# Moving the second attention block's output-bias add on the residual into the DVE's attention output loop

A Trainium2 kernel in raw Bass, reviewed for correctness before it was run.

## The reference

~~~python
import numpy as np
import jax
import jax.numpy as jnp
def _softmax(x, axis=-1):
    return jax.nn.softmax(x, axis=axis)
def _gelu(x):
    return jax.nn.gelu(x, approximate=True)
def _silu(x):
    return jax.nn.silu(x)
def _sigmoid(x):
    return jax.nn.sigmoid(x)
def _layernorm(x, axis=-1, eps=1e-05):
    m = jnp.mean(x, axis=axis, keepdims=True)
    v = jnp.var(x, axis=axis, keepdims=True)
    return (x - m) / jnp.sqrt(v + eps)
def _scatter_add(tgt, idx, src, axis=0):
    return tgt.at[idx].add(src)
def _segment_sum(src, seg, n):
    return jax.ops.segment_sum(src, seg, n)
kernel_name = 'mk_vit_tower_postln_d2_tok_img1024_r4_68bce4'
def setup_inputs(seed: int=0):
    np.random.seed(seed)
    _w = jnp.asarray
    def _rec_inputs():
        import jax
        import jax.numpy as jnp
        _rk = jax.random.key(seed)
        x = -4.65018e-05 + 0.999886 * jax.random.normal(jax.random.fold_in(_rk, 1), (16, 3, 96, 96), jnp.float32)
        return x
    x = _rec_inputs()
    def _L0_tok_setup():
        import jax, jax.numpy as jnp
        import numpy as np
        P = 16
        key = jax.random.key(seed)
        k1, k2, k3 = jax.random.split(key, 3)
        B, C, H, W_ = (64, 3, 128, 128)
        D = 256
        x = jax.random.normal(k1, (B, C, H, W_), dtype=jnp.float32)
        W = jax.random.normal(k2, (C * P * P, D), dtype=jnp.float32) * (1.0 / np.sqrt(C * P * P))
        b = jax.random.normal(k3, (D,), dtype=jnp.float32) * 0.01
        return {'x': x, 'W': W, 'b': b}
    _L0_tok_all = _L0_tok_setup()
    _L0_tok_in = {k: v for k, v in _L0_tok_all.items() if k in ('W', 'b')}
    del _L0_tok_all
    def _L0_attn_setup():
        import jax, jax.numpy as jnp
        import numpy as np
        import math
        NUM_BUCKETS = 32
        MAX_DISTANCE = 128
        HEADS = 16
        D_MODEL = 256
        def _relative_position_bucket(rel_pos, num_buckets=NUM_BUCKETS, max_distance=MAX_DISTANCE):
            n = jnp.maximum(-rel_pos, 0)
            max_exact = num_buckets // 2
            is_small = n < max_exact
            val_large = max_exact + (jnp.log(jnp.maximum(n, 1).astype(jnp.float32) / max_exact) / math.log(max_distance / max_exact) * (num_buckets - max_exact)).astype(jnp.int32)
            val_large = jnp.minimum(val_large, num_buckets - 1)
            return jnp.where(is_small, n, val_large)
        key = jax.random.key(seed)
        ks = jax.random.split(key, 7)
        d = D_MODEL
        s = 1.0 / math.sqrt(d)
        x = jax.random.normal(ks[0], (2, 512, d), dtype=jnp.float32)
        Wq = jax.random.normal(ks[1], (d, d), dtype=jnp.float32) * s
        Wk = jax.random.normal(ks[2], (d, d), dtype=jnp.float32) * s
        Wv = jax.random.normal(ks[3], (d, d), dtype=jnp.float32) * s
        Wo = jax.random.normal(ks[4], (d, d), dtype=jnp.float32) * s
        bo = jnp.zeros((d,), dtype=jnp.float32)
        rel_emb = jax.random.normal(ks[5], (NUM_BUCKETS, HEADS), dtype=jnp.float32) * 0.02
        return {'x': x, 'Wq': Wq, 'Wk': Wk, 'Wv': Wv, 'Wo': Wo, 'bo': bo, 'rel_emb': rel_emb}
    _L0_attn_all = _L0_attn_setup()
    _L0_attn_in = {k: v for k, v in _L0_attn_all.items() if k in ('Wq', 'Wk', 'Wv', 'Wo', 'bo', 'rel_emb')}
    del _L0_attn_all
    def _L0_ffn_setup():
        import jax, jax.numpy as jnp
        import numpy as np
        D = 256
        I = 128
        E = 32
        K = 4
        T = 2 * 512
        C = 2 * T * K // E
        key = jax.random.key(seed)
        ks = jax.random.split(key, 9)
        bf = jnp.bfloat16
        std = 0.02
        x = jax.random.normal(ks[0], (2, 512, D), dtype=jnp.float32).astype(bf)
        gate_w = (std * jax.random.normal(ks[1], (E, D), dtype=jnp.float32)).astype(bf)
        bias = jnp.zeros((E,), jnp.float32)
        W1 = (std * jax.random.normal(ks[2], (E, D, I), dtype=jnp.float32)).astype(bf)
        W3 = (std * jax.random.normal(ks[3], (E, D, I), dtype=jnp.float32)).astype(bf)
        W2 = (std * jax.random.normal(ks[4], (E, I, D), dtype=jnp.float32)).astype(bf)
        sw1 = (std * jax.random.normal(ks[5], (I, D), dtype=jnp.float32)).astype(bf)
        sw3 = (std * jax.random.normal(ks[6], (I, D), dtype=jnp.float32)).astype(bf)
        sw2 = (std * jax.random.normal(ks[7], (D, I), dtype=jnp.float32)).astype(bf)
        return {'x': x, 'gate_w': gate_w, 'bias': bias, 'W1': W1, 'W3': W3, 'W2': W2, 'sw1': sw1, 'sw3': sw3, 'sw2': sw2}
    _L0_ffn_all = _L0_ffn_setup()
    _L0_ffn_in = {k: v for k, v in _L0_ffn_all.items() if k in ('gate_w', 'bias', 'W1', 'W3', 'W2', 'sw1', 'sw3', 'sw2')}
    del _L0_ffn_all
    def _L1_attn_setup():
        import jax, jax.numpy as jnp
        import numpy as np
        B, C, D_MODEL, N_HEADS = (2, 512, 256, 16)
        def rotary_matrix(context_length: int, d: int) -> jnp.ndarray:
            half = d // 2
            i = jnp.arange(half, dtype=jnp.float32)
            theta = 10000.0 ** (-2.0 * (i - 1.0) / d)
            m = jnp.arange(context_length, dtype=jnp.float32)
            ang = m[:, None] * theta
            c, s = (jnp.cos(ang), jnp.sin(ang))
            ev = 2 * jnp.arange(half)
            od = ev + 1
            R = jnp.zeros((context_length, d, d), jnp.float32)
            R = R.at[:, ev, ev].set(c)
            R = R.at[:, ev, od].set(-s)
            R = R.at[:, od, ev].set(s)
            R = R.at[:, od, od].set(c)
            return R
        key = jax.random.key(seed)
        k1, k2, k3, k4 = jax.random.split(key, 4)
        x = jax.random.normal(k1, (B, C, D_MODEL), dtype=jnp.float32)
        w_qkv = jax.random.normal(k2, (3 * D_MODEL, D_MODEL), dtype=jnp.float32) * 0.02
        w_out = jax.random.normal(k3, (D_MODEL, D_MODEL), dtype=jnp.float32) * 0.02
        b_out = jax.random.normal(k4, (D_MODEL,), dtype=jnp.float32) * 0.02
        return {'x': x, 'w_qkv': w_qkv, 'w_out': w_out, 'b_out': b_out}
    _L1_attn_all = _L1_attn_setup()
    _L1_attn_in = {k: v for k, v in _L1_attn_all.items() if k in ('w_qkv', 'w_out', 'b_out')}
    del _L1_attn_all
    def _L1_ffn_setup():
        import jax, jax.numpy as jnp
        import numpy as np
        T, Z, D_DIM = (8, 512, 256)
        N_EXP, P_SLOT, H = (64, 32, 256)
        LN_EPS = 1e-05
        key = jax.random.key(seed)
        k = jax.random.split(key, 5)
        s = 0.02
        return {'x': jax.random.normal(k[0], (T, Z, D_DIM), dtype=jnp.float32), 'phi_w': jax.random.normal(k[1], (N_EXP * P_SLOT, D_DIM), dtype=jnp.float32) * s, 'phi_b': jax.random.normal(k[2], (N_EXP * P_SLOT,), dtype=jnp.float32) * s, 'expert_w': jax.random.normal(k[3], (N_EXP, D_DIM, H), dtype=jnp.float32) * s, 'expert_b': jax.random.normal(k[4], (N_EXP, H), dtype=jnp.float32) * s}
    _L1_ffn_all = _L1_ffn_setup()
    _L1_ffn_in = {k: v for k, v in _L1_ffn_all.items() if k in ('phi_w', 'phi_b', 'expert_w', 'expert_b')}
    del _L1_ffn_all
    return {'x': x, 'L0_tok_W': _L0_tok_in['W'], 'L0_tok_b': _L0_tok_in['b'], 'L0_attn_Wq': _L0_attn_in['Wq'], 'L0_attn_Wk': _L0_attn_in['Wk'], 'L0_attn_Wv': _L0_attn_in['Wv'], 'L0_attn_Wo': _L0_attn_in['Wo'], 'L0_attn_bo': _L0_attn_in['bo'], 'L0_attn_rel_emb': _L0_attn_in['rel_emb'], 'L0_ffn_gate_w': _L0_ffn_in['gate_w'], 'L0_ffn_bias': _L0_ffn_in['bias'], 'L0_ffn_W1': _L0_ffn_in['W1'], 'L0_ffn_W3': _L0_ffn_in['W3'], 'L0_ffn_W2': _L0_ffn_in['W2'], 'L0_ffn_sw1': _L0_ffn_in['sw1'], 'L0_ffn_sw3': _L0_ffn_in['sw3'], 'L0_ffn_sw2': _L0_ffn_in['sw2'], 'L1_attn_w_qkv': _L1_attn_in['w_qkv'], 'L1_attn_w_out': _L1_attn_in['w_out'], 'L1_attn_b_out': _L1_attn_in['b_out'], 'L1_ffn_phi_w': _L1_ffn_in['phi_w'], 'L1_ffn_phi_b': _L1_ffn_in['phi_b'], 'L1_ffn_expert_w': _L1_ffn_in['expert_w'], 'L1_ffn_expert_b': _L1_ffn_in['expert_b']}
def reference(x, L0_tok_W, L0_tok_b, L0_attn_Wq, L0_attn_Wk, L0_attn_Wv, L0_attn_Wo, L0_attn_bo, L0_attn_rel_emb, L0_ffn_gate_w, L0_ffn_bias, L0_ffn_W1, L0_ffn_W3, L0_ffn_W2, L0_ffn_sw1, L0_ffn_sw3, L0_ffn_sw2, L1_attn_w_qkv, L1_attn_w_out, L1_attn_b_out, L1_ffn_phi_w, L1_ffn_phi_b, L1_ffn_expert_w, L1_ffn_expert_b):
    import jax
    import jax.numpy as jnp
    def _L0_tok_ref(x, W, b):
        import jax, jax.numpy as jnp
        import numpy as np
        P = 16
        B, C, H, W_ = x.shape
        nh, nw = (H // P, W_ // P)
        patches = x.reshape(B, C, nh, P, nw, P)
        patches = patches.transpose(0, 2, 4, 1, 3, 5)
        patches = patches.reshape(B, nh * nw, C * P * P)
        return jnp.einsum('bnk,kd->bnd', patches, W) + b
    def _L0_attn_ref(x, Wq, Wk, Wv, Wo, bo, rel_emb):
        import jax, jax.numpy as jnp
        import numpy as np
        import math
        NUM_BUCKETS = 32
        MAX_DISTANCE = 128
        HEADS = 16
        D_MODEL = 256
        def _relative_position_bucket(rel_pos, num_buckets=NUM_BUCKETS, max_distance=MAX_DISTANCE):
            n = jnp.maximum(-rel_pos, 0)
            max_exact = num_buckets // 2
            is_small = n < max_exact
            val_large = max_exact + (jnp.log(jnp.maximum(n, 1).astype(jnp.float32) / max_exact) / math.log(max_distance / max_exact) * (num_buckets - max_exact)).astype(jnp.int32)
            val_large = jnp.minimum(val_large, num_buckets - 1)
            return jnp.where(is_small, n, val_large)
        b, n, d = x.shape
        h = HEADS
        dh = d // h
        scale = dh ** (-0.5)
        q = (x @ Wq).reshape(b, n, h, dh).transpose(0, 2, 1, 3)
        k = (x @ Wk).reshape(b, n, h, dh).transpose(0, 2, 1, 3)
        v = (x @ Wv).reshape(b, n, h, dh).transpose(0, 2, 1, 3)
        sim = jnp.einsum('bhid,bhjd->bhij', q, k) * scale
        pos = jnp.arange(n, dtype=jnp.int32)
        rel_pos = pos[None, :] - pos[:, None]
        buckets = _relative_position_bucket(rel_pos)
        bias = rel_emb[buckets]
        sim = sim + jnp.transpose(bias, (2, 0, 1))[None]
        mask_value = -jnp.finfo(sim.dtype).max
        causal_mask = jnp.triu(jnp.ones((n, n), dtype=bool), k=1)
        sim = jnp.where(causal_mask[None, None], mask_value, sim)
        attn = jax.nn.softmax(sim, axis=-1)
        out = jnp.einsum('bhij,bhjd->bhid', attn, v)
        out = out.transpose(0, 2, 1, 3).reshape(b, n, d)
        return out @ Wo + bo
    def _L0_ffn_ref(x, gate_w, bias, W1, W3, W2, sw1, sw3, sw2):
        import jax, jax.numpy as jnp
        import numpy as np
        D = 256
        I = 128
        E = 32
        K = 4
        T = 2 * 512
        C = 2 * T * K // E
        X = x.reshape(-1, D)
        logits = (X @ gate_w.T).astype(jnp.float32)
        scores = jax.nn.sigmoid(logits)
        _, idx = jax.lax.top_k(scores + bias[None, :], K)
        w = jnp.take_along_axis(scores, idx, axis=-1)
        w = w / jnp.clip(jnp.sum(w, axis=-1, keepdims=True), 1e-12, None)
        w = w.astype(x.dtype)
        eid = idx.reshape(-1)
        onehot = (eid[:, None] == jnp.arange(E)[None, :]).astype(jnp.int32)
        pos = jnp.take_along_axis(jnp.cumsum(onehot, axis=0) - 1, eid[:, None], axis=1)[:, 0]
        valid = pos < C
        posc = jnp.minimum(pos, C - 1)
        Xrep = jnp.repeat(X, K, axis=0)
        xe = jnp.zeros((E, C, D), x.dtype).at[eid, posc].add(jnp.where(valid[:, None], Xrep, jnp.zeros((), x.dtype)))
        h = jax.nn.silu(jnp.einsum('ecd,edi->eci', xe, W1)) * jnp.einsum('ecd,edi->eci', xe, W3)
        ye = jnp.einsum('eci,eid->ecd', h, W2)
        gflat = jnp.where(valid, w.reshape(-1), jnp.zeros((), x.dtype))
        yrows = ye[eid, posc] * gflat[:, None]
        out = yrows.reshape(-1, K, D).sum(axis=1)
        out = out + jax.nn.silu(X @ sw1.T) * (X @ sw3.T) @ sw2.T
        return out.reshape(x.shape)
    def _L1_attn_ref(x, w_qkv, w_out, b_out):
        import jax, jax.numpy as jnp
        import numpy as np
        B, C, D_MODEL, N_HEADS = (2, 512, 256, 16)
        def rotary_matrix(context_length: int, d: int) -> jnp.ndarray:
            half = d // 2
            i = jnp.arange(half, dtype=jnp.float32)
            theta = 10000.0 ** (-2.0 * (i - 1.0) / d)
            m = jnp.arange(context_length, dtype=jnp.float32)
            ang = m[:, None] * theta
            c, s = (jnp.cos(ang), jnp.sin(ang))
            ev = 2 * jnp.arange(half)
            od = ev + 1
            R = jnp.zeros((context_length, d, d), jnp.float32)
            R = R.at[:, ev, ev].set(c)
            R = R.at[:, ev, od].set(-s)
            R = R.at[:, od, ev].set(s)
            R = R.at[:, od, od].set(c)
            return R
        b, c, d = x.shape
        h = N_HEADS
        dh = d // h
        qkv = x @ w_qkv.T
        q, k, v = jnp.split(qkv, 3, axis=-1)
        q = q.reshape(b, c, h, dh).transpose(0, 2, 1, 3)
        k = k.reshape(b, c, h, dh).transpose(0, 2, 1, 3)
        v = v.reshape(b, c, h, dh).transpose(0, 2, 1, 3)
        R = rotary_matrix(c, dh)
        q_rot = jnp.einsum('bhci,cij->bhcj', q, R)
        k_rot = jnp.einsum('bhci,cij->bhcj', k, R)
        scale = jnp.sqrt(jnp.float32(dh))
        attn_num = jnp.exp(jnp.einsum('bhqd,bhkd->bhqk', q_rot, k_rot) / scale)
        attn_den = jnp.exp(jnp.einsum('bhqd,bhkd->bhqk', q, k) / scale)
        attn_den = jnp.sum(attn_den, axis=-1, keepdims=True)
        attn = attn_num / attn_den
        causal = jnp.tril(jnp.ones((c, c), jnp.float32))[None, None]
        attn = jnp.where(causal == 0, 0.0, attn)
        y = jnp.einsum('bhqk,bhkd->bhqd', attn, v)
        y = y.transpose(0, 2, 1, 3).reshape(b, c, d)
        return y @ w_out.T + b_out
    def _L1_ffn_ref(x, phi_w, phi_b, expert_w, expert_b):
        import jax, jax.numpy as jnp
        import numpy as np
        T, Z, D_DIM = (8, 512, 256)
        N_EXP, P_SLOT, H = (64, 32, 256)
        LN_EPS = 1e-05
        t, z, d = x.shape
        n = expert_w.shape[0]
        p = phi_w.shape[0] // n
        logits = (jnp.einsum('tzd,ed->tze', x, phi_w) + phi_b).reshape(t, z, n, p)
        D = jax.nn.softmax(logits, axis=3)
        C = jax.nn.softmax(logits, axis=2)
        X_tilde = jnp.einsum('tznp,tzd->npd', D, x)
        X_tilde = jnp.clip(X_tilde, -33000.0, 65000.0)
        mu = jnp.mean(X_tilde, axis=-1, keepdims=True)
        var = jnp.mean(jnp.square(X_tilde - mu), axis=-1, keepdims=True)
        X_tilde = (X_tilde - mu) * jax.lax.rsqrt(var + LN_EPS)
        X_tilde = jnp.tanh(X_tilde)
        Y_tilde = jnp.einsum('npd,ndH->npH', X_tilde, expert_w) + expert_b[:, None, :]
        Y = jnp.einsum('tznp,npH->tzH', C, Y_tilde)
        return Y
    h = _L0_tok_ref(x, L0_tok_W, L0_tok_b)
    h = _layernorm(h + _L0_attn_ref(h, L0_attn_Wq, L0_attn_Wk, L0_attn_Wv, L0_attn_Wo, L0_attn_bo, L0_attn_rel_emb), axis=-1)
    h = _layernorm(h + _L0_ffn_ref(h, L0_ffn_gate_w, L0_ffn_bias, L0_ffn_W1, L0_ffn_W3, L0_ffn_W2, L0_ffn_sw1, L0_ffn_sw3, L0_ffn_sw2), axis=-1)
    h = _layernorm(h + _L1_attn_ref(h, L1_attn_w_qkv, L1_attn_w_out, L1_attn_b_out), axis=-1)
    h = _layernorm(h + _L1_ffn_ref(h, L1_ffn_phi_w, L1_ffn_phi_b, L1_ffn_expert_w, L1_ffn_expert_b), axis=-1)
    return h
_drawn_inputs = setup_inputs
def setup_inputs(seed=0):
    import zlib
    import numpy as np
    out = dict(_drawn_inputs(seed))
    spreads = {'L0_attn_bo': (0.0, 0.1), 'L0_ffn_bias': (0.0, 0.8)}
    factors = {'L0_attn_rel_emb': 8.0,
     'L0_ffn_gate_w': 8.0,
     'L0_ffn_W1': 8.0,
     'L0_ffn_W3': 8.0,
     'L0_ffn_W2': 8.0,
     'L0_ffn_sw1': 5.369,
     'L0_ffn_sw3': 5.194,
     'L0_ffn_sw2': 5.195,
     'L1_ffn_phi_b': 25.664}
    for name, (base, spread) in spreads.items():
        noise = np.random.default_rng([zlib.crc32(name.encode()), seed]).standard_normal(out[name].shape)
        drawn = base * np.exp(spread * noise) if base else spread * noise
        out[name] = jnp.asarray(drawn.astype(out[name].dtype))
    for name, factor in factors.items():
        out[name] = (out[name] * factor).astype(out[name].dtype)
    return out
~~~

## The kernel before

This version passed the check below.

Parts that the change does not touch are left out, as marked.

~~~python
from contextlib import ExitStack
import concourse.bass as bass
from concourse import mybir
ALU = mybir.AluOpType
ACT = mybir.ActivationFunctionType
AX = mybir.AxisListType
F32 = mybir.dt.float32
F16 = mybir.dt.float16
BF16 = mybir.dt.bfloat16
U32 = mybir.dt.uint32
I32 = mybir.dt.int32
P = 128
NIMG, SEQ = 16, 36
TOK = NIMG * SEQ
D = 256
KD = D // P
TILES = -(-TOK // P)
TPAD = TILES * P
LAST = TOK - (TILES - 1) * P
HEADS, DH = 16, 16
HH = HEADS // KD
GROUP = NIMG // 2
GT = GROUP * SEQ
SLOT = 64
PAIRS = NIMG // 2
PATCH_K = 768 // P
NEXP, TOPK, CAP = 32, 4, 256
CHUNKS = [(0, 256), (256, TOK - 256)]
SE, SP = 64, 32
NP_ = SE * SP
NPT = NP_ // P
HALF = NP_ // 2
PAIRS_OF_SLOTS = NPT // 2
EPS = 1e-5
TURNED = ((0, 2 * P), (2 * P, TPAD))
SCALE = DH ** -0.5
MOE_W = 2 * KD * P + D
MOE_CHUNK = 3
PARTS = 6
MOE_LAG = 6
GATE_LAG = 3
TURN_AT = 6
BIAS_FIRST = 6
PHI_FIRST = 36
UNITS = 2 * (NEXP + 1)
EW_SLOTS = 32
C_SCALE = 1024.0
W_SCALE = 256.0
SPLIT = ((0, 0), (0, 1), (1, 0))
EW_DMA = 2
BUCKETS = 32
CF = {}
CB = {}
# ... lines 54 to 58 left out
CF_W = _at
# ... lines 60 to 63 left out
CB_W = _at + _at % 2
# ... lines 65 to 75 left out
def build(nc, a, out):
    ctx = ExitStack()
    with ctx:
        def sb(name, shape, dt=F32):
            return ctx.enter_context(nc.sbuf_tensor("sb_" + name, shape, dt))
        def sem(name):
            return ctx.enter_context(nc.semaphore(name))
        bank = [ctx.enter_context(nc.psum_tensor(f"bank{i}", [P, 512], F32)) for i in range(8)]
# ... lines 84 to 89 left out
        tokb = sb("tokb", [P, KD])
        attn_b = sb("attn_b", [P, D])
        route_b = sb("route_b", [P, NEXP])
        relp = sb("relp", [96, HEADS], BF16)
# ... lines 94 to 124 left out
        BD = carve(0, 4, GROUP, HH, SEQ)
# ... lines 126 to 135 left out
        PT = carve(at, 2, HEADS // 2, 2, SEQ); at += 2 * HEADS * SEQ
# ... lines 137 to 159 left out
        L = carve(at, TILES, NP_); at += TILES * NP_
        Eb = carve(at, 3, HALF)
        Dp = carve(at + 3 * HALF, 3 * HALF).bitcast(F16).rearrange("p (b j n) -> p b j n", b=3, j=2)
        CT = carve(at, 2 * NPT * P).bitcast(F16).rearrange("p (b j n t) -> p b j n t", b=2, j=2, n=NPT)
# ... lines 164 to 172 left out
        AW_SLOTS, PHI_SLOTS, BIAS_SLOTS = 6, NP_ // D, NP_ // (2 * KD * D)
        PARTS_AT = 8
        UPPER_AT = PARTS_AT + PHI_SLOTS
# ... lines 176 to 182 left out
        PHI_E = PARTS_AT - BIAS_SLOTS
        UPPER_E = PHI_E + PHI_SLOTS
        AW_E = UPPER_E + EW_SLOTS - UPPER_AT
        PARTS_E = AW_E + AW_SLOTS
        AGAIN = PARTS_E + BIAS_SLOTS + PHI_SLOTS
# ... lines 188 to 195 left out
        gT_dram = nc.dram_tensor("gT_scratch", [NEXP, TOK], F32, kind="Internal").ap()
        S = {}
        def s(name):
            if name not in S:
                S[name] = sem(name)
            return S[name]
        for n in ("ld_bo1 ld_const ld_attn0 ld_attn1 ld_phi ld_phib ld_gate ld_out "
                  "dve_chain").split():
            s(n)
# ... lines 205 to 229 left out
        def _(sp):
# ... lines 231 to 235 left out
            sp.dma_start(tokb[:, :], a["tok_b"]).then_inc(s("ld_const"), 16)
            sp.dma_start(attn_b[:, :], a["bo0"].partition_broadcast(P)).then_inc(s("ld_const"), 16)
            sp.dma_start(route_b[:, :], a["route_b"].partition_broadcast(P)).then_inc(s("ld_const"), 16)
            sp.dma_start(relf[:, 0, :], a["rel_emb"]).then_inc(s("ld_const"), 16)
# ... lines 240 to 277 left out
            sp.wait_ge(s("w2_used"), UNITS)
            sp.dma_start(attn_b[:, :], a["bo1"].partition_broadcast(P)).then_inc(s("ld_bo1"), 16)
            load_experts(UPPER_E, AW_E - 4)
            sp.wait_ge(s("rope_ok"), 8)
# ... lines 282 to 639 left out
        def _(act):
            A = nc.scalar.activation
# ... lines 642 to 850 left out
        def _(dve):
            V = nc.vector
            ch = Chain(dve, s("dve_chain"))
            link = ch.link
            def layernorm(signal, counts, groups, k_last):
                for b0, b1 in groups:
                    for b in range(b0, b1):
                        dve.wait_ge(s(signal), counts[b])
                        w, k = (2, P) if b < 2 else (1, k_last)
                        link(V.tensor_tensor(
                            h[0:k, 2 * b:2 * b + w, :], bank[b][0:k, 0:w * D].rearrange("p (t d) -> p t d", t=w),
                            h[0:k, 2 * b:2 * b + w, :], ALU.add))
                        for t in range(2 * b, 2 * b + w):
                            m = V.bn_stats(stats[:, t, :], h[:, t, :])
# ... lines 865 to 867 left out
            def normed(t0, t1, signal):
# ... lines 869 to 871 left out
                roots[0] += 1
                V.tensor_scalar(ln[:, 0, t0:t1], mv[:, t0:t1, 1], EPS, None, ALU.add).then_inc(s("var_ok"), 1)
                dve.wait_ge(s("std_ok"), roots[0])
                link(V.reciprocal(ln[:, 2, t0:t1], ln[:, 1, t0:t1]))
# ... lines 876 to 879 left out
            def turned(n):
                for i, (c0, c1) in enumerate(TURNED):
                    dve.wait_ge(s("lnT_mm"), 2 * n - 1 + i)
                    V.tensor_copy(hT[:, 1, c0:c1], bank[4 + 2 * i][:, 0:c1 - c0]).then_inc(s("lnT_sb"), 1)
            high_count = [0]
            def low_rows():
                for i, (c0, c1) in enumerate(TURNED):
                    for dh in range(KD):
                        high_count[0] += 1
                        dve.wait_ge(s("xhi_ok"), high_count[0])
                        V.tensor_tensor(xlo[:, dh, c0:c1], bank[3 + 2 * i + dh][:, 0:c1 - c0], xhi[:, dh, c0:c1],
                                        ALU.subtract).then_inc(s("lnT_sb"), 1)
            def newton_step(t0, t1):
                v, y, x = ln[:, 0, t0:t1], ln[:, 2, t0:t1], ln[:, 3, t0:t1]
                link(V.tensor_tensor(x, y, y, ALU.mult))
                link(V.scalar_tensor_tensor(x, x, -0.5, v, ALU.mult, ALU.mult))
                link(V.scalar_tensor_tensor(y, x, 1.5, y, ALU.add, ALU.mult))
            def values_evac(b, im, signal, first=0):
                v = bank[first + b][64 * im:64 * im + 64, :].rearrange("p (j h a d) -> p j h a d", j=2, a=2, d=DH)
                for par in range(2):
                    to = Vbd[64 * par:64 * par + 64, 4 * b:4 * b + 4].rearrange("p (j i) h d -> p j i h d", i=2)
                    m = V.tensor_copy(to[:, :, im, :, DH * par:DH * par + DH], v[:, :, :, par, :])
                m.then_inc(s(signal), 1)
            def expand(to, src):
                return V.tensor_tensor(to, src.unsqueeze(2).broadcast_to([P, GROUP, HH, SEQ]),
                                       c["head"].unsqueeze(1).unsqueeze(3).broadcast_to([P, GROUP, HH, SEQ]),
                                       ALU.mult)
            V.memset(spare[:, :], 1.0).then_inc(s("spare_ok"), 1)
            V.memset(hT[:, :, TOK:TPAD], 0.0).then_inc(s("hT_zero"), 1)
            dve.wait_ge(s("ld_const"), 96)
            link(V.tensor_copy(relp[0:32, :], relf[:, 0, :]))
            link(V.tensor_tensor(relf[:, 1, :], relf[:, 0, :], relp[0:32, :], ALU.subtract))
            link(V.tensor_copy(relp[32:64, :], relf[:, 1, :]))
            link(V.tensor_copy(sm0[0:32, 0, 0].bitcast(BF16)[:, 0:HEADS], relf[:, 1, :]))
            link(V.tensor_tensor(relf[:, 1, :], relf[:, 1, :], sm0[0:32, 0, 0].bitcast(BF16)[:, 0:HEADS],
                                 ALU.subtract))
            V.tensor_copy(relp[64:96, :], relf[:, 1, :]).then_inc(s("relp_ok"), 1)
            dve.wait_ge(s("bias_mm"), 1)
            for hf in range(2):
                k0 = hf * (SEQ // 2)
                m = V.tensor_tensor(
                    bias0[:, :, k0:k0 + SEQ // 2],
                    bank[6 + hf][:, 0:SEQ // 2 * HEADS].rearrange("p (k h) -> p h k", h=HEADS),
                    c["cmask"][:, k0:k0 + SEQ // 2].unsqueeze(1).broadcast_to([P, HEADS, SEQ // 2]), ALU.add)
            m.then_inc(s("bias_ok"), 1)
            for i in range(3):
                dve.wait_ge(s("h_tr"), i + 1)
                w = 2 if i < 2 else 1
                V.tensor_tensor(h[:, 2 * i:2 * i + w, :],
                                bank[4 + i % 2][:, 0:w * D].rearrange("p (t d) -> p t d", t=w),
                                attn_b[:, :].unsqueeze(1).broadcast_to([P, w, D]), ALU.add).then_inc(s("h_res"), 1)
            dve.wait_ge(s("hT_mm"), 4)
            for g in range(2):
                dve.wait_ge(s("k_mm"), 2 * g + 1)
                expand(BD[:, piece(g, 0)], bank[4 + piece(g, 0)][:, 0:GT].rearrange("p (i t) -> p i t", i=GROUP))\
                    .then_inc(s("kbd_ok"), 1)
            def add0(i):
                dve.wait_ge(s("sc_mm"), i + 1)
                if i >= 3:
                    dve.wait_ge(s("p_ok"), i - 2)
                for dh in range(KD):
                    m = V.tensor_tensor(S0[:, i % 3, 8 * dh:8 * dh + 8, :],
                                        bank[2 * (i % 2) + dh][:, 0:288].rearrange("p (h k) -> p h k", h=8),
                                        bias0[:, 8 * dh:8 * dh + 8, :], ALU.add)
                m.then_inc(s("sc_free"), 1)
                dve.wait_ge(s("sc_free"), i + 1)
                V.tensor_reduce(sm0[:, i % 3, 0, :], S0[:, i % 3], AX.X, ALU.max).then_inc(s("mx_ok"), 1)
            def sum0(i):
                dve.wait_ge(s("exp_ok"), i + 1)
                link(V.tensor_reduce(sm0[:, i % 3, 1, :], S0[:, i % 3], AX.X, ALU.add))
                V.reciprocal(sm0[:, i % 3, 2, :], sm0[:, i % 3, 1, :]).then_inc(s("rs_ok"), 1)
            def out0(i):
                dve.wait_ge(s("av_mm"), i + 1)
                V.tensor_copy(oT[:, :, 2 * i * SEQ:2 * (i + 1) * SEQ],
                              bank[6 + i % 2][:, 0:4 * SEQ].rearrange("p (a b) -> p a b", a=KD)).then_inc(s("oT_ok"), 1)
            for i in range(PAIRS + 4):
                if i < PAIRS:
                    add0(i)
                if i == 1:
                    dve.wait_ge(s("zero_ok"), 4)
                    for b in range(4):
                        dve.wait_ge(s("v_mm"), b + 1)
                        values_evac(b, 1, "v_sb_d", 4)
                if 1 <= i <= PAIRS:
                    sum0(i - 1)
                if i >= 4:
                    out0(i - 4)
            layernorm("wo_mm", (2, 4, 5), ((0, 1), (1, 3)), P)
            low_rows()
            dve.wait_ge(s("route_sc"), 1)
            link(V.tensor_tensor(rsc[:, 2], rsc[:, 1], route_b[:, :].unsqueeze(1).broadcast_to([P, TILES, NEXP]),
                                 ALU.add))
            for t in range(TILES):
                m = V.max(rmax[:, t, :], rsc[:, 2, t, :])
            link(m)
            for t in range(TILES):
                m = V.max_index(ridx[:, t, :].bitcast(U32), rmax[:, t, :], rsc[:, 2, t, :])
            link(m)
            link(V.tensor_tensor(req, c["iota"].unsqueeze(1).unsqueeze(3).broadcast_to([P, TILES, NEXP, TOPK]),
                                 ridx[:, :, 0:TOPK].bitcast(U32).unsqueeze(2).broadcast_to([P, TILES, NEXP, TOPK]),
                                 ALU.is_equal))
            link(V.tensor_reduce(rsc[:, 3], req, AX.X, ALU.add))
            V.tensor_copy(maskb, rsc[:, 3]).then_inc(s("mask_ok"), 1)
            link(V.tensor_tensor(rsc[:, 4], rsc[:, 1], rsc[:, 3], ALU.mult))
            link(V.tensor_reduce(rsum[:, 0, :], rsc[:, 4], AX.X, ALU.add))
            link(V.tensor_scalar(rsum[:, 0, :], rsum[:, 0, :], 1e-12, None, ALU.max))
            link(V.reciprocal(rsum[:, 1, :], rsum[:, 0, :]))
            link(V.tensor_tensor(rsc[:, 4], rsc[:, 4], rsum[:, 1, :].unsqueeze(2).broadcast_to([P, TILES, NEXP]),
                                 ALU.mult))
            dve.wait_ge(s("pos_mm"), 1)
            link(V.tensor_scalar(rsc[:, 6], bank[7][:, 0:TILES * NEXP].rearrange("p (t e) -> p t e", t=TILES),
                                 float(CAP), None, ALU.is_lt))
            V.tensor_tensor(rsc[:, 5], rsc[:, 4], rsc[:, 6], ALU.mult).then_inc(s("g_ok"), 1)
            def product(u):
                n = CHUNKS[u % 2][1]
                dve.wait_ge(s("silu_ok"), u + 1)
                if u > GATE_LAG:
                    dve.wait_ge(s("m_ok"), u - GATE_LAG)
                V.tensor_tensor(act_p[:, u % (GATE_LAG + 1), 0:n], bank[4 + 2 * (u % 2)][:, 0:n], act_s[:, u % 2, 0:n],
                                ALU.mult).then_inc(s("p1_ok"), 1)
            def rest(u):
                n = CHUNKS[u % 2][1]
                dve.wait_ge(s("hi_ok"), u + 1)
                V.tensor_tensor(act_r[:, u % 2, 0:n], act_m[:, u % 3, 0:n], parts[:, u % PARTS, 0, 0:n],
                                ALU.subtract).then_inc(s("rest_ok"), 1)
            def low_part(u):
                n = CHUNKS[u % 2][1]
                dve.wait_ge(s("mid_ok"), u + 1)
                V.tensor_tensor(parts[:, u % PARTS, 2, 0:n], act_r[:, u % 2, 0:n], parts[:, u % PARTS, 1, 0:n],
                                ALU.subtract).then_inc(s("parts_ok"), 1)
            def split_phi(u):
                if u in range(PHI_FIRST + 1, PHI_FIRST + 17, 2):
                    q = (u - PHI_FIRST) // 2
                    k, o = eighth(q)
                    dve.wait_ge(s("phi_hi"), q + 1)
                    V.scalar_tensor_tensor(phip[:, 1, k, o], phi[:, k, o], W_SCALE, phip[:, 0, k, o], ALU.mult,
                                           ALU.subtract).then_inc(s("phi_lo"), 1)
                step = u - BIAS_FIRST
                if 0 <= step < 28:
                    step, o = step % 7, slice(step // 7 * 512, (step // 7 + 1) * 512)
                    rows = slice(*((0, 96), (0, 96), (0, 96), (32, 64), (64, 96), (64, 96), (64, 96))[step])
                    b, part = phib[rows, o], phib3[rows, o]
                    if u == BIAS_FIRST:
                        dve.wait_ge(s("ld_phib"), 16)
                    if step == 0:
                        link(V.tensor_scalar(b, b, W_SCALE / 32, None, ALU.mult))
                    elif step in (2, 5):
                        link(V.tensor_tensor(b, b, part, ALU.subtract))
                    elif step < 6:
                        link(V.tensor_copy(part, b))
                    else:
                        V.tensor_copy(part, b).then_inc(s("phib_ok"), 1)
            for u in range(UNITS + GATE_LAG + 1):
                if u < UNITS:
                    product(u)
                if u > GATE_LAG:
                    low_part(u - GATE_LAG - 1)
                if GATE_LAG <= u < UNITS + GATE_LAG:
                    rest(u - GATE_LAG)
                split_phi(u)
            layernorm("w2_used", (UNITS - 1, UNITS, UNITS), ((0, 1), (1, 3)), LAST)
            turned(2)
            swap = [i ^ 1 for i in range(32)]
            def by_image(v):
                return v.rearrange("p (i t) -> p i t", i=GROUP)
            for n in range(8):
                g, dh = n % 2, (n // 2) % 2
                dve.wait_ge(s("qk_act"), n + 1)
                if n < 4:
                    src, to = by_image(Qs[:, 1, 2 * g + dh, :]), by_image(Qs[:, 0, 2 * g + dh, :])
                else:
                    src, to = (pads[:, kind, dh, g * GROUP:(g + 1) * GROUP, 0:SEQ] for kind in (1, 0))
                if n == 4:
                    dve.wait_ge(s("zero_ok"), 6)
                swapped, turned_x = by_image(rt[:, n % 2, 0]), by_image(rt[:, n % 2, 1])
                V.tensor_tensor(turned_x, src, c["cos"].unsqueeze(1).broadcast_to([P, GROUP, SEQ]), ALU.mult)
                link(V.stream_shuffle(swapped, src, swap))
                link(V.tensor_tensor(swapped, swapped, c["sin"].unsqueeze(1).broadcast_to([P, GROUP, SEQ]), ALU.mult))
                V.tensor_tensor(to, turned_x, swapped, ALU.add).then_inc(s("rope_ok"), 1)
            dve.wait_ge(s("zero_ok"), 6)
            for j in range(4):
                dve.wait_ge(s("v1_mm"), j + 1)
                values_evac(j, 1, "v1_d", 4)
            def plain1(u):
                dve.wait_ge(s("s1_mm"), 4 * (u - 1))
                expand(BD[:, 2 * (u % 2) + 1], Qs[:, 1, u, :].rearrange("p (i t) -> p i t", i=GROUP))\
                    .then_inc(s("q1d_ok"), 1)
            def out1(st):
                u, j = st // 4, st % 4
                g, dh = u // 2, u % 2
                dve.wait_ge(s("av1_mm"), st + 1)
                link(V.reciprocal(dn1[:, st % 2, :], bank[5 + 2 * (st % 2)][:, 0:2 * SEQ]))
                o = (g * GROUP + 2 * j) * SEQ
                V.tensor_tensor(oT[:, dh, o:o + 2 * SEQ], bank[4 + 2 * (st % 2)][:, 0:2 * SEQ], dn1[:, st % 2, :],
                                ALU.mult).then_inc(s("o1_ok"), 1)
            for st in range(17):
                if st >= 1:
                    out1(st - 1)
                if st in (4, 8):
                    plain1(st // 4 + 1)
            dve.wait_ge(s("ld_bo1"), 16)
            for t in range(TILES):
                m = V.tensor_tensor(h[:, t, :], h[:, t, :], attn_b[:, :], ALU.add)
            link(m)
            layernorm("wo1_mm", (2, 4, 5), ((0, 1), (1, 3)), P)
            low_rows()
            def max_c(t, hf):
                V.tensor_reduce(smC[:, t, 2 * hf, :],
                                L[:, t, hf * HALF:(hf + 1) * HALF].rearrange("p (n s) -> p s n", s=SP), AX.X,
                                ALU.max).then_inc(s("pC"), 1)
                if hf:
                    dve.wait_ge(s("pC"), TILES + t + 1)
                    V.tensor_tensor(smC[:, t, 0, :], smC[:, t, 0, :], smC[:, t, 2, :], ALU.max).then_inc(s("mC"), 1)
            def sum_c(t):
                dve.wait_ge(s("eC"), t + 1)
                link(V.tensor_reduce(smC[:, t, 1, :], L[:, t, :].rearrange("p (n s) -> p s n", s=SP), AX.X,
                                     ALU.add))
                return ch.mark(V.reciprocal(smC[:, t, 1, :], smC[:, t, 1, :]))
            def norm_c(t, summed):
                ch.need(summed)
                V.tensor_tensor(L[:, t, :].rearrange("p (n s) -> p n s", s=SP),
                                L[:, t, :].rearrange("p (n s) -> p n s", s=SP),
                                smC[:, t, 1, :].unsqueeze(1).broadcast_to([P, SE, SP]),
                                ALU.mult).then_inc(s("nC"), 1)
            def max_d(u):
                hf, t = u // TILES, u % TILES
                dve.wait_ge(s("l_sb"), 2 * u + 2)
                V.tensor_reduce(smD[:, u % 2, 0, :],
                                L[:, t, hf * HALF:(hf + 1) * HALF].rearrange("p (n s) -> p n s", s=SP), AX.X,
                                ALU.max).then_inc(s("mD"), 1)
            def sum_d(u):
                dve.wait_ge(s("eD"), u + 1)
                if u >= 2:
                    dve.wait_ge(s("nD"), u - 1)
                link(V.tensor_reduce(smD[:, u % 2, 1, :], Eb[:, u % 3].rearrange("p (n s) -> p n s", s=SP), AX.X,
                                     ALU.add))
                V.reciprocal(smD[:, u % 2, 1, :], smD[:, u % 2, 1, :]).then_inc(s("rD"), 1)
            def low_d(u):
                dve.wait_ge(s("dh_ok"), u + 1)
                V.scalar_tensor_tensor(Dp[:, u % 3, 1, :], Eb[:, u % 3, :], C_SCALE, Dp[:, u % 3, 0, :], ALU.mult,
                                       ALU.subtract).then_inc(s("dl_ok"), 1)
            def slots_clip(hf):
                dve.wait_ge(s("xt_mm"), TILES * (hf + 1))
                for b in range(4):
                    V.tensor_scalar(Xs[:, 8 * hf + 2 * b:8 * hf + 2 * b + 2, :],
                                    bank[4 + b][:, :].rearrange("p (n d) -> p n d", n=2), -33000.0 * C_SCALE, 65000.0 * C_SCALE,
                                    ALU.max, ALU.min).then_inc(s("xt_sb"), 1)
            def slots_stats(n0, n1):
                dve.wait_ge(s("xt_sb"), 4 * (n0 // 8 + 1))
                for n in range(n0, n1):
                    m = V.bn_stats(stats[:, n % 8, :], Xs[:, n, :])
                return ch.mark(m)
            def slots_variance(hf, last):
                ch.need(last)
                for n in range(8):
                    m = V.bn_aggr(mv[:, n, :], stats[:, n, :])
                link(m)
                link(V.tensor_scalar(ln[:, 0, 8 * hf:8 * hf + 8], mv[:, 0:8, 1], EPS * C_SCALE ** 2, None, ALU.add))
            def slots_norm(hf):
                o = slice(8 * hf, 8 * hf + 8)
                guess = ln[:, 2, o].bitcast(I32)
                link(V.tensor_scalar(guess, ln[:, 0, o].bitcast(I32), 1, None, ALU.logical_shift_right))
                link(V.tensor_scalar(guess, guess, -1, 0x5F3759DF, ALU.mult, ALU.add))
                for _ in range(3):
                    newton_step(8 * hf, 8 * hf + 8)
                V.scalar_tensor_tensor(ln[:, 4, o], mv[:, 0:8, 0], -1.0, ln[:, 2, o], ALU.mult, ALU.mult)\
                    .then_inc(s("xln"), 1)
            def slots_out(m):
                hf = m // 4
                dve.wait_ge(s("yt_mm"), m + 1)
                if m % 4 == 0:
                    dve.wait_ge(ld_eb[hf], 64)
                b = ebr[hf][:, 2 * (m % 4):2 * (m % 4) + 2, :].rearrange("p n d -> p (n d)")
                V.tensor_tensor(b, bank[2 + m % 2][:, :], b, ALU.add).then_inc(s("yt_sb"), 1)
            for u in range(2 * TILES + 2):
                if u == TILES + 3:
                    slots_clip(0)
                if u < 2 * TILES:
                    max_d(u)
                if 1 <= u <= 2 * TILES:
                    sum_d(u - 1)
                if u >= 2:
                    low_d(u - 2)
                if u < 2 * TILES - 2:
                    max_c(u % TILES, u // TILES)
                if u == 2 * TILES:
                    last = slots_stats(0, 8)
            slots_variance(0, last)
            slots_norm(0)
            max_c(TILES - 2, 1)
            max_c(TILES - 1, 1)
            def weights_low(t):
                for b in range(4):
                    dve.wait_ge(s("ct_sb"), 4 * t + b + 1)
                    n = slice(4 * b, 4 * b + 4)
                    V.scalar_tensor_tensor(CT[:, t % 2, 1, n].rearrange("p a b -> p (a b)"), bank[4 + b][:, :],
                                           C_SCALE, CT[:, t % 2, 0, n].rearrange("p a b -> p (a b)"), ALU.mult,
                                           ALU.subtract).then_inc(s("ct_lo"), 1)
            slots_clip(1)
            last = slots_stats(8, 16)
            for m in range(PAIRS_OF_SLOTS):
                slots_out(m)
                if m == 0:
                    slots_variance(1, last)
                    slots_norm(1)
                if m in (1, 3):
                    summed = sum_c(m // 2)
                if m in (2, 4):
                    norm_c(m // 2 - 1, summed)
                if m == TURN_AT - 1:
                    weights_low(0)
            norm_c(2, sum_c(2))
            for t in range(TILES):
                k = tiles(t)
                if t + 1 < TILES:
                    weights_low(t + 1)
                if t + 3 < TILES:
                    norm_c(t + 3, sum_c(t + 3))
                dve.wait_ge(s("y_mm"), t + 1)
                V.scalar_tensor_tensor(h[0:k, t, :], bank[t % 2][0:k, 0:D], 1.0 / C_SCALE, h[0:k, t, :], ALU.mult,
                                       ALU.add).then_inc(s("y_sb"), 1)
                dve.wait_ge(s("y_sb"), t + 1)
                m = V.bn_stats(stats[:, t, :], h[:, t, :])
                if t == TILES - 2:
                    link(m)
                    normed(0, t + 1, "fin_ok")
            link(m)
            normed(TILES - 1, TILES, "fin_ok")
        @block.gpsimd
        def _(pool):
            G = nc.gpsimd
            pool.wait_ge(s("hT_mm"), 4)
            G.memset(pads[:, 0, :, :, SEQ:SLOT], 0.0).then_inc(s("zero_ok"), 1)
            G.memset(xTi[:, :, :, SEQ:SLOT], 0.0).then_inc(s("zero_ok"), 1)
            G.memset(Vbd[:, :, :, :], 0.0).then_inc(s("zero_ok"), 1)
            G.memset(oT[:, :, TOK:TPAD], 0.0)
            G.memset(Pb[:, :, :, :, :], 0.0).then_inc(s("zero_ok"), 1)
            for dh in range(KD):
                pool.wait_ge(s("hT_sb"), 2 * (dh + 1))
                G.tensor_copy(xTi[:, dh, :, 0:SEQ], hT[:, dh, 0:TOK].rearrange("p (i t) -> p i t", i=NIMG))\
                    .then_inc(s("xTi_ok"), 1)
            def bcast(v):
                return v.unsqueeze(2).broadcast_to([P, HEADS, SEQ])
            def norm0(i):
                pool.wait_ge(s("rs_ok"), i + 1)
                if i >= 2:
                    pool.wait_ge(s("tr_mm"), i - 1)
                G.tensor_tensor(Pb[:, i % 2].rearrange("p a b c -> p (a b) c")[:, :, 0:SEQ], S0[:, i % 3],
                                bcast(sm0[:, i % 3, 2, :]), ALU.mult).then_inc(s("p_ok"), 1)
            for i in range(PAIRS + 1):
                if i < PAIRS:
                    pool.wait_ge(s("mx_ok"), i + 1)
                    G.tensor_tensor(S0[:, i % 3], S0[:, i % 3], bcast(sm0[:, i % 3, 0, :]), ALU.subtract)\
                        .then_inc(s("sub_ok"), 1)
                if i >= 1:
                    norm0(i - 1)
            for u in range(UNITS):
                e, (t0, n) = u // 2, CHUNKS[u % 2]
                pool.wait_ge(s("p1_ok"), u + 1)
                if u >= 3:
                    pool.wait_ge(s("rest_ok"), u - 2)
                if e == 0:
                    G.tensor_copy(act_m[:, u % 3, 0:n], act_p[:, u % (GATE_LAG + 1), 0:n]).then_inc(s("m_ok"), 1)
                    continue
                pool.wait_ge(ld_g[(e - 1) % 3], 16 * ((e - 1) // 3 + 1))
                G.tensor_tensor(act_m[:, u % 3, 0:n], act_p[:, u % (GATE_LAG + 1), 0:n], gbc[:, (e - 1) % 3, t0:t0 + n],
                                ALU.mult).then_inc(s("m_ok"), 1)
            pool.wait_ge(s("w2_used"), UNITS)
            G.memset(pads[:, :, :, :, SEQ:SLOT], 0.0).then_inc(s("zero_ok"), 1)
            G.memset(xTi[:, :, :, SEQ:SLOT], 0.0)
            G.memset(Vbd[:, :, :, :], 0.0).then_inc(s("zero_ok"), 1)
            for dh in range(KD):
                pool.wait_ge(s("lnT_sb"), 8)
                G.tensor_copy(xTi[:, dh, :, 0:SEQ], hT[:, dh, 0:TOK].rearrange("p (i t) -> p i t", i=NIMG))\
                    .then_inc(s("x1i"), 1)
            def rotated1(u):
                if u >= 2:
                    pool.wait_ge(s("s1_mm"), 4 * (u - 1))
                pool.wait_ge(s("rope_ok"), (1, 3, 2, 4)[u])
                src = Qs[:, 0, u, :].rearrange("p (i t) -> p i t", i=GROUP)
                G.tensor_tensor(BD[:, 2 * (u % 2)], src.unsqueeze(2).broadcast_to([P, GROUP, HH, SEQ]),
                                c["head"].unsqueeze(1).unsqueeze(3).broadcast_to([P, GROUP, HH, SEQ]),
                                ALU.mult).then_inc(s("q1p_ok"), 1)
            rotated1(0)
            rotated1(1)
            for st in range(16):
                pool.wait_ge(s("e1_ok"), st + 1)
                v = E1[:, st % 3, 0].rearrange("p a b c -> p (a b) c")
                G.tensor_tensor(v, v, c["keep"].unsqueeze(1).broadcast_to([P, 8, SEQ]), ALU.mult)\
                    .then_inc(s("e1m_ok"), 1)
                if st % 4 == 3 and st < 8:
                    rotated1(st // 4 + 2)
            def by_expert(v):
                return v.rearrange("p (n s) -> p n s", s=SP)
            def sub_d(u):
                hf, t = u // TILES, u % TILES
                pool.wait_ge(s("mD"), u + 1)
                if u >= 3:
                    pool.wait_ge(s("dl_ok"), u - 2)
                G.tensor_tensor(by_expert(Eb[:, u % 3]), by_expert(L[:, t, hf * HALF:(hf + 1) * HALF]),
                                smD[:, u % 2, 0, :].unsqueeze(2).broadcast_to([P, HALF // SP, SP]),
                                ALU.subtract).then_inc(s("sD"), 1)
            def norm_d(u):
# ... lines 1283 to 1310 left out
NAMES = ["patches", "tok_w", "tok_b", "wq0", "wk0", "wv0", "wo0", "bo0", "rel_emb", "gate_w", "route_b", "moe_w",
# ... lines 1312 to 1343 left out
def kernel(**inputs):
# ... lines 1345 to 1376 left out
    for name in NAMES:
        v = _np.ascontiguousarray(host[name])
        arrays[f"in_{name}_dram"] = v
        args.append(nc.dram_tensor(f"in_{name}_dram", v.shape, _mybir.dt.from_np(v.dtype), kind="ExternalInput").ap())
    out = nc.dram_tensor("out_0_dram", (TOK, D), _mybir.dt.float32, kind="ExternalOutput").ap()
# ... lines 1382 to 1385 left out
~~~

## The change

The second attention block's output bias must be added to the residual `h` before the output projection is accumulated and normalised. Instead of adding it to all five token tiles in one burst after the attention output loop, the code spreads the adds over steps 6 to 10, one tile per step, where the DVE would otherwise wait for `av1_mm`. The wait for the bias load moves to step 6. One `link(m)` after the loop still orders the adds before the layernorm that reads `h`.

~~~diff
--- before.py
+++ after.py
@@ -1076,11 +1076,12 @@
                 if st >= 1:
                     out1(st - 1)
                 if st in (4, 8):
                     plain1(st // 4 + 1)
-            dve.wait_ge(s("ld_bo1"), 16)
-            for t in range(TILES):
-                m = V.tensor_tensor(h[:, t, :], h[:, t, :], attn_b[:, :], ALU.add)
+                if st in range(6, 6 + TILES):
+                    if st == 6:
+                        dve.wait_ge(s("ld_bo1"), 16)
+                    m = V.tensor_tensor(h[:, st - 6, :], h[:, st - 6, :], attn_b[:, :], ALU.add)
             link(m)
             layernorm("wo1_mm", (2, 4, 5), ((0, 1), (1, 3)), P)
             low_rows()
             def max_c(t, hf):
~~~

## The check

The check is the build for the chip, then a run in the instruction-level simulator with its race detector on. The run must end, and the outputs must be finite and agree with the reference within bounds. The ways it can end:

A. it passes
B. a data race: two accesses to the same memory (SBUF, PSUM or DRAM) that nothing orders, a PSUM bank conflict among them
C. a semaphore race: a wait that different increments can meet, or an increment or clear that is not ordered with a wait and can change what the wait sees
D. deadlock or hang: instructions wait on each other for ever, whether the build finds the cycle, the simulator stops, or the run times out
E. NaN or inf turns up in an output or on the way
F. wrong values: finite, but they differ from the reference by more than the check allows
G. a read of memory that was never written or still holds another tile's data, or an access out of bounds
H. the build refuses the kernel: no space, an operand or instruction that the hardware rules do not allow, or a check of the builder such as low-precision accumulation
I. the chip stops the program with an error

## The review, before the run

**Shapes and trips.** `TOK` is 576, so `TILES` is 5. `range(6, 11)` lies inside `range(17)`, and `st - 6` covers tiles 0 to 4 once each. Operands and dtypes are unchanged. Safe.

**attn_b.** SP reloads it after `sp.wait_ge(s("w2_used"), UNITS)` and signals `ld_bo1`. The DVE passed that same count in the layernorm before this phase. The load does not depend on steps 6 to 16, so the earlier wait should neither deadlock nor read old data. The first block's reads of `attn_b` are far behind.

**h.** The normalised rows are written and then transposed by PE. `turned(2)` waits for `lnT_mm` 3 and 4, which cover both ranges of `TURNED`, before the rope code begins. After that the visible attention code works on buffers such as `Qs`, `pads`, `Vbd`, `BD` and `E1`, not on `h`. The earlier adds appear safe against other engines, though the PE and ACT bodies are not shown.

**PSUM.** The moved add touches no bank. The bank use in `out1` is unchanged.

**dve_chain: the least trusted place.** `link` puts an increment on the instruction it is given, advances a running count and makes the DVE wait for that count. This reading comes from its uses, since the body of `Chain` is left out. It holds only if the instruction given to `link` is the next to increment the chain in program order. Before the change, the last add directly preceded `link(m)`.

Now `m` is the add issued at step 10, while `link(m)` is called after step 16. In between, `out1(10)` to `out1(15)` each call `link(V.reciprocal(dn1[:, st % 2, :], ...))`. The helper functions do not rebind this `m`, so the late call attaches its increment to the step-10 instruction.

Let K be the chain count after the link in `out1(9)`:

- Step 10: the tile 4 add finishes and raises the semaphore to K+1. The Python count is still K.
- Step 11: the reciprocal of `out1(10)` is built with count K+1, so the DVE waits for K+1. The add has already supplied it. The reciprocal's own increment makes K+2.
- Step 12: the wait is for K+2, supplied by the previous reciprocal. The same shift holds through step 16.
- After the loop: the wait is for K+7. Six reciprocals and one add supply exactly that, so there is no hang, and the layernorm is correctly ordered after the adds.

Six waits are therefore one increment too weak. In each, `V.tensor_tensor(oT[...], bank[...], dn1[:, st % 2, :], ALU.mult)` reads `dn1` with nothing guaranteeing that the reciprocal just before it has landed. No other wait stands between the two. The Trainium skill's page "VectorE: DVE Perf Modes" says that same-engine program order does not make a read after write safe without a semaphore. The kernel agrees: it links or self-waits such pairs, as in `sum0` and `max_c`.

**Semaphore race or data race.** Both increments come from the DVE in queue order. The kernel already relies on that order elsewhere: `p1_ok` is raised by successive `product` calls and counted one by one on Pool. So the increment that meets K+1 is well defined; it is simply the wrong one. The natural report is a read/write race on `dn1` within the DVE. If the detector treated the two completions as unordered, it would report a semaphore race instead.

**Numerics.** The arithmetic and the order of additions per element are the same. Values could go wrong only through stale `dn1`, and the race detector should speak first.

A 5%, B 78%, C 11%, D 1%, E 1%, F 2%, G 1%, H 1%, I 0%

Forecast: B

## The result

The version failed with a data race.

~~~text
RaceCondition: Single-core race (core 0)
READ(sb_xhi) without proper synchronization with prior op WRITE(sb_xhi) which is DVE instruction #456, but this READ is only synchronized with DVE instructions through #455.
Prior Instruction I-5303 : DVE Reciprocal wait:S[av1_mm]>=11 out=[dt.float32@sb_xhi_set:[[640, 128], [1, 72]]] in=[dt.float32@bank5_set:[[512, 128], [1, 72]]]  update:S[dve_chain]++1
Current Instruction I-5305 : DVE TensorTensor wait:S[dve_chain]>=105 out=[dt.float32@sb_r1_set+19888:[[24768, 128], [1, 72]]] in=[dt.float32@bank4_set:[[512, 128], [1, 72]], dt.float32@sb_xhi_set:[[640, 128], [1, 72]]] op=AluOpType.mult  update:S[o1_ok]++1
~~~

## The repair

A later version passed the same check. Against the failing version:

~~~diff
--- before.py
+++ after.py
@@ -1074,20 +1074,20 @@
                                 ALU.mult).then_inc(s("o1_ok"), 1)
             for st in range(17):
                 if st >= 1:
                     out1(st - 1)
                 if st in (4, 8):
                     plain1(st // 4 + 1)
                 if st in range(6, 6 + TILES):
                     if st == 6:
                         dve.wait_ge(s("ld_bo1"), 16)
-                    m = V.tensor_tensor(h[:, st - 6, :], h[:, st - 6, :], attn_b[:, :], ALU.add)
-            link(m)
+                    biased = ch.mark(V.tensor_tensor(h[:, st - 6, :], h[:, st - 6, :], attn_b[:, :], ALU.add))
+            ch.need(biased)
             layernorm("wo1_mm", (2, 4, 5), ((0, 1), (1, 3)), P)
             low_rows()
             def max_c(t, hf):
                 V.tensor_reduce(smC[:, t, 2 * hf, :],
                                 L[:, t, hf * HALF:(hf + 1) * HALF].rearrange("p (n s) -> p s n", s=SP), AX.X,
                                 ALU.max).then_inc(s("pC"), 1)
                 if hf:
                     dve.wait_ge(s("pC"), TILES + t + 1)
                     V.tensor_tensor(smC[:, t, 0, :], smC[:, t, 0, :], smC[:, t, 2, :], ALU.max).then_inc(s("mC"), 1)
~~~

## Why

The fault is the distance between two lines. The add now runs inside the loop as `m = V.tensor_tensor(h[:, st - 6, :], h[:, st - 6, :], attn_b[:, :], ALU.add)`, last at trip `st` = 10, while `link(m)` still stands after trip 16. How `Chain` counts is read from its uses. `link` puts a `dve_chain` increment on the instruction it is given, advances a running count and makes the DVE wait for that count. This is sound only if the linked instruction is the next one, in program order, to raise the chain.

Before the change, the last add directly preceded `link(m)`. In the failing version `out1(10)` to `out1(15)`, at trips 11 to 16, each link a reciprocal first.

The message can be placed. The prior instruction waits for `av1_mm` >= 11, and `out1(st)` waits for `st + 1`, so it is `out1(10)` at trip 11. Its source `bank5` agrees with `5 + 2 * (st % 2)` for an even step, and 72 columns is `2 * SEQ`. The written tensor is `dn1[:, st % 2, :]`, whose storage is reported as `sb_xhi`.

The multiply that follows waits for `dve_chain` >= 105. That is the value the builder counted for the reciprocal, so the count was 104 after `out1(9)`. The late `link(m)` put an increment on the trip-10 add. When the program runs, that add raises the chain from 104 to 105, and the reciprocal raises it to 106.

The multiply's wait can therefore be met before the reciprocal has finished. The tool says so: the write is DVE instruction #456, and the read is synchronised only through #455. In code order the add is the DVE instruction directly before that reciprocal, which fits #455.

By the same count, trips 12 to 16 wait for 106 to 110, each supplied by the previous reciprocal. After the loop, the wait for 111 is supplied by one add and six reciprocals, so that wait would not hang. Only the first of the six weak waits is reported.

In the repair, `biased = ch.mark(V.tensor_tensor(...))` counts and increments each add where it is issued, so count and program order agree again. The reciprocal's link in `out1(10)` then waits for the reciprocal's own increment. `ch.need(biased)` takes over the other duty of `link(m)`: it orders the last add, and with the in-order chain the earlier ones, before `layernorm`. `sum_c` and `norm_c` use the same pair.

This cures the fault: each multiply now really waits for the reciprocal it reads. The move of the adds into the loop, the choice of steps 6 to 10 and the earlier `ld_bo1` wait are unchanged in the version that passed, so none of them by itself was the cause.

Marking all five adds may be more than is needed. Marking only the last one, or calling `link(m)` inside the loop at trip 10, should also restore the order; neither was run. The instruction listing of the add and its increment is not printed, so that it is #455 is inferred from the count and the code order.

## On a chip

It may do harm on a chip. The Trainium skill's page "VectorE: DVE Perf Modes" reports stale same-engine reads after writes on trn2 when no semaphore or other DVE instruction stands between them, and here the multiply directly follows the reciprocal with a wait that an earlier instruction meets, so it could multiply by old `dn1` contents and give wrong values. This exact pair of instructions and shape was not run on a chip.

## The review in hindsight

The forecast of B was right, and so was the place. The deciding step was "Now `m` is the add issued at step 10, while `link(m)` is called after step 16", followed by the count from K. With K = 104 that count gives the printed wait of 105 in `out1(10)`, met by the add instead of the reciprocal.

The review also showed that the final wait is still supplied, which ruled out a hang on that wait. It argued that successive DVE increments come in a defined order, which made a semaphore race the less likely report. It expected a report on `dn1`; the tool names the storage `sb_xhi`.

Its clearance of `attn_b`, `h` and the earlier `ld_bo1` wait is borne out by the repaired version, which keeps those lines and passes. No real flaw stands out.

## What to carry to other kernels

When an instruction is moved away from the call that attaches its semaphore increment, list every other increment of that semaphore that now falls between the two. If the builder counts in call order and the engine increments in program order, each wait in between can be met one increment too early, while the final total still comes out right. A run that would not hang is therefore no proof that the waits are tied to the right instructions. Attach and count the increment where the instruction is issued, and place only the wait later.
